# A change to a kernel

A Trainium2 kernel in raw Bass. Each change is traced through the code before it is run; then its result is given, and at the end why.

## The inputs

From the reference program:

~~~python
kernel_name = 'mk_adaln_d2_jaxref_r8_d8c63c'
~~~

The reference program's inputs, by name, type and shape:

~~~text
L0_attn_x: float32 [16, 256, 128]
L0_attn_Wattn: float32 [128, 384]
L0_attn_battn: float32 [384]
L0_attn_Wproj: float32 [128, 128]
L0_attn_bproj: float32 [128]
L0_attn_embk: float32 [128, 8]
L0_attn_embv: float32 [128, 8]
L0_ffn_gate_w: float32 [128, 8]
L0_ffn_c_fc: float32 [8, 128, 512]
L0_ffn_fc_bias: float32 [8, 1, 512]
L0_ffn_c_proj: float32 [8, 512, 128]
L0_ffn_proj_bias: float32 [8, 1, 128]
L0_c: float32 [16, 128]
L0_wmod: float32 [128, 768]
L1_attn_wq: float32 [128, 128]
L1_attn_bq: float32 [128]
L1_attn_wk: float32 [128, 128]
L1_attn_bk: float32 [128]
L1_attn_wv: float32 [128, 128]
L1_attn_bv: float32 [128]
L1_attn_wo: float32 [128, 128]
L1_attn_bo: float32 [128]
L1_attn_wi1: float32 [64, 128]
L1_attn_bi1: float32 [64]
L1_attn_wi2: float32 [1, 64]
L1_attn_bi2: float32 [1]
L1_ffn_Wr: float32 [128, 8]
L1_ffn_br: float32 [8]
L1_ffn_Wi: float32 [8, 128, 512]
L1_ffn_bi: float32 [8, 512]
L1_ffn_Wg: float32 [8, 128, 512]
L1_ffn_bg: float32 [8, 512]
L1_ffn_Wo: float32 [8, 512, 128]
L1_ffn_bo: float32 [8, 128]
L1_ffn_gamma: float32 [8, 128]
L1_ffn_beta: float32 [8, 128]
L1_c: float32 [16, 128]
L1_wmod: float32 [128, 768]
~~~

## The kernel

This version passes the check below. Parts that the changes do not touch are left out, as marked.

~~~python
from contextlib import ExitStack
import concourse.bass as bass
from concourse import mybir
ALU = mybir.AluOpType
ACT = mybir.ActivationFunctionType
AX = mybir.AxisListType
F32 = mybir.dt.float32
I32 = mybir.dt.int32
U32 = mybir.dt.uint32
P = 128
B, T, C, H = 16, 256, 128, 16
HD = C // H
NTOK = B * T
NT = NTOK // P
CH = 512
# ... lines 16 to 23 left out
HALVES = 2 * B
E = 8
def view(ap, offset, dims):
    return bass.AP(ap.tensor, ap.offset + offset, [list(ap.ap[0])] + dims)
def wait(eng, sem, value):
    if isinstance(value, int) and value <= 0:
        return
    eng.wait_ge(sem, value)
def phase_semaphore(nc, k, name):
    sem = nc.alloc_semaphore(name)
# ... lines 34 to 42 left out
        self.eng, self.sem, self.n = eng, sem, 0
# ... lines 44 to 49 left out
        def sb(n, s, dt=F32):
            return ctx.enter_context(nc.sbuf_tensor(n, s, dt))
        def sem(n):
            return phase_semaphore(nc, k, n)
# ... lines 54 to 137 left out
        def sb(n, s, dt=F32):
            return ctx.enter_context(nc.sbuf_tensor(n + name, s, dt))
        def sem(n):
            return phase_semaphore(nc, k, n + name)
        stats = sb("stats", [P, NT, 6])
        moments = sb("moments", [P, NT, 2])
        std, rstd, shift = sb("std", [P, NT]), sb("rstd", [P, NT]), sb("shift", [P, NT])
# ... lines 145 to 151 left out
        turned, stats_ready, var_ready, std_ready = sem("turned"), sem("stats_ready"), sem("var_ready"), sem("std_ready")
# ... lines 153 to 253 left out
GROUPS = H // 4
QUADRANT = 4 * HD
# ... lines 256 to 316 left out
def spread(sp, a, b):
    for z in range(2):
        for t in range(TB):
            at = 64 * z + HD * t
            sp.dma_start(a.q_spread[at:at + HD, b % 2, :, :],
                         bass.AP(a.q_dram.tensor, 64 * z * NTOK + b * T, [[NTOK, HD], [HD * NTOK, 8], [1, T]])
                         ).then_inc(a.spread_in[b % 2], 16)
# ... lines 324 to 332 left out
def rel_project_phase(nc, k, a):
    with ExitStack() as ctx:
        def sem(n):
            return phase_semaphore(nc, k, n)
# ... lines 337 to 339 left out
        q_ready, k_ready, v_ready = sem("q_ready0"), sem("k_ready0"), sem("v_ready0")
# ... lines 341 to 377 left out
        def _(act):
            act.wait_ge(w_in, 48)
            for n in range(NCH):
                act.wait_ge(q_ready, n + 1)
                act.activation(a.qT[:, n * CH:(n + 1) * CH], ps[:, n % 2, :], ACT.Identity,
                               bias=bqk[:, 0:1]).then_inc(q_copied, 1)
# ... lines 384 to 405 left out
def rel_attention_phase(nc, k, a):
    with ExitStack() as ctx:
        def sb(n, s, dt=F32):
            return ctx.enter_context(nc.sbuf_tensor(n, s, dt))
        def sem(n):
            return phase_semaphore(nc, k, n)
        v_diag = sb("v_diag0", [P, 2, 2, H, QUADRANT])
        prob = sb("prob", [P, 2, GROUPS, 2 * T])
        neg_max = sb("neg_max", [P, 2, GROUPS, 2])
        probT = sb("probT", [P, 3, GROUPS, 4, P])
        rel_y = sb("rel_y", [P, 2, 2 * NB, H, 4])
        rden, y_T, upd = sb("rden0", [P, T]), sb("y_T0", [P, 2, T]), sb("upd0", [P, 2, T])
        ps_s = ctx.enter_context(nc.psum_tensor("ps_s", [P, GROUPS, CH], F32))
        ps_t = ctx.enter_context(nc.psum_tensor("ps_t", [P, 2, CH], F32))
        ps_r = ctx.enter_context(nc.psum_tensor("ps_r", [P, CH], F32))
        ps_y = ctx.enter_context(nc.psum_tensor("ps_y", [P, 2, T], F32))
        v_ready, high_clear, low_clear = sem("v_ready"), sem("high_clear"), sem("low_clear")
        score, future_out, maxed, subbed, expd = sem("score"), sem("future_out"), sem("maxed"), sem("subbed"), sem("expd")
        turned, copied, rel_done, rel_masked = sem("turned"), sem("copied"), sem("rel_done"), sem("rel_masked")
        y_done, rden_ready, y_ready, projd, gated, added = (sem(n) for n in ("y_done", "rden_ready", "y_ready", "projd", "gated", "added"))
        block = ctx.enter_context(nc.Block())
        PAIRS = NP * B
        def exists(m):
            return 0 <= m < PAIRS
# ... lines 430 to 453 left out
        def _(pool):
            def values(b):
                wait(pool, y_done, b - 1)
                for ch in range(2):
                    m = pool.tensor_copy(view(v_diag[:, b % 2, ch, 0, :], 0, [[16 * HD, 4], [5 * HD, 4], [1, HD]]),
                                         view(a.v[:, (2 * b + ch) * C:(2 * b + ch + 1) * C], 0, [[QUADRANT, 4], [HD, 4], [1, HD]]))
                m.then_inc(v_ready, 1)
            def add(b):
                pool.wait_ge(gated, b + 1)
                xs = k.xT[:, b * T:(b + 1) * T]
                pool.tensor_tensor(xs, xs, upd[:, b % 2, :], ALU.add).then_inc(added, 1)
# ... lines 465 to 476 left out
        def _(pe):
            def scores(m):
# ... lines 479 to 488 left out
                for s in range(2):
                    for hp in range(2):
                        for i in range(4):
                            for z in range(2):
                                tile = 4 * (2 * j + s) + i
                                at = T + TB * z - TB * tile
                                x = pe.matmul(ps_s[rows(i), 2 * z + hp, s * n:(s + 1) * n],
                                              a.q_rel[64 * z:64 * (z + 1), b % 2, tile, hp, :],
                                              a.e_rel[64 * z:64 * (z + 1), at:at + n], start=False, stop=True,
                                              skip_group_check=True)
                x.then_inc(score, 1)
            def turn(m):
                n = keys(m)
                pe.wait_ge(expd, m + 1)
                t = turns(m)
                for s in range(2):
                    for ch, ks in chunks(m):
                        wait(pe, copied, t - 1)
                        for p in range(GROUPS):
                            at = s * n + ch * P
                            x = pe.transpose(ps_t[0:ks, t % 2, p * P:(p + 1) * P], prob[:, m % 2, p, at:at + ks], k.ident[:, :])
                        x.then_inc(turned, 1)
                        t += 1
# ... lines 512 to 525 left out
            def values(b, half, heads):
# ... lines 527 to 549 left out
            def project(b):
                pe.wait_ge(y_ready, b + 1)
                pe.matmul(ps_y[:, 0, :], a.wproj[:, :], y_T[:, b % 2, :], start=True, stop=True).then_inc(projd, 1)
# ... lines 553 to 572 left out
        def _(dve):
            def shift(m):
# ... lines 575 to 577 left out
                dve.tensor_tensor(edge, edge, view(a.future[:, :, :], 0, [[0, GROUPS], [PAIR, 2], [1, PAIR]]),
                                  ALU.add).then_inc(future_out, 1)
                dve.wait_ge(future_out, m + 1)
                dve.tensor_reduce(neg_max[:, m % 2, :, :], split(ps_s[:, 0, :], m), AX.X, ALU.max, negate=True).then_inc(maxed, 1)
                dve.wait_ge(maxed, m + 1)
                wait(dve, turned, turns(m - 1) if m >= 2 else 0)
                dve.tensor_tensor(split(prob[:, m % 2, 0, :], m), split(ps_s[:, 0, :], m),
                                  view(neg_max[:, m % 2, :, :], 0, [[2, GROUPS], [1, 2], [0, n]]), ALU.add).then_inc(subbed, 1)
            def mask(m):
                b, j = place(m)
                dve.wait_ge(rel_done, m + 1)
                dve.tensor_tensor(rel_y[:, b % 2, 4 * j:4 * j + 4, :, :], ps_r[:, 0:T].rearrange("p (w h t) -> p w h t", w=4, h=H),
                                  view(a.head_mask[:, :], 0, [[0, 4], [0, H], [1, 4]]), ALU.mult).then_inc(rel_masked, 1)
            def normalize(b):
                dve.wait_ge(y_done, b + 1)
                dve.reciprocal(rden[:, :], ps_y[:, 1, :]).then_inc(rden_ready, 1)
                dve.wait_ge(rden_ready, b + 1)
                dve.tensor_tensor(y_T[:, b % 2, :], ps_y[:, 0, :], rden[:, :], ALU.mult).then_inc(y_ready, 1)
            dve.memset(probT[:, 0, :, :, :], 0.0)
            dve.memset(probT[:, 2, :, :, :], 0.0).then_inc(low_clear, 1)
            for m in range(PAIRS + 4):
                b, j = place(m)
                if exists(m):
                    shift(m)
                if exists(m - 2):
                    mask(m - 2)
                if b >= 1 and j == 2:
                    normalize(b - 1)
        @block.scalar
        def _(act):
            def exp(m):
                act.wait_ge(subbed, m + 1)
                p_ = split(prob[:, m % 2, 0, :], m)
                act.activation(p_, p_, ACT.Exp).then_inc(expd, 1)
            def copy(m):
                j = m % NP
                t = turns(m)
                for s in range(2):
                    for ch, ks in chunks(m):
                        act.wait_ge(turned, t + 1)
                        act.activation(probT[0:ks, store(m, ch), :, (2 * j + s) % 4, :],
                                       ps_t[0:ks, t % 2, :].rearrange("p (g c) -> p g c", g=GROUPS), ACT.Copy).then_inc(copied, 1)
                        t += 1
            def gate(b):
                act.wait_ge(projd, b + 1)
                wait(act, added, b - 1)
                act.activation(upd[:, b % 2, :], ps_y[:, 0, :], ACT.Identity, scale=k.mod[:, 0, 2, b:b + 1],
                               bias=a.gate_bias[:, b:b + 1]).then_inc(gated, 1)
            act.wait_ge(low_clear, 1)
            for m in range(PAIRS + 4):
                b, j = place(m)
                if exists(m - 1):
                    copy(m - 1)
                if j == 3 and b >= 1:
                    gate(b - 1)
# ... lines 633 to 639 stand in the diff
    w_rows, wi1_rows, bq, bi1, bi2, wi2, bkv = a.w_rows, a.wi1_rows, a.bq, a.bi1, a.bi2, a.wi2, a.bkv
    def column(name, n):
        return d[name].rearrange("(p o) -> p o", o=1)[0:n, :]
    def beside(block):
        @block.sync
        def _(sp):
            for i, name in enumerate(("wq", "wk", "wv", "wo")):
                sp.dma_start(w_rows[:, i, :], d["L1_attn_" + name]).then_inc(w_in, 16)
            sp.dma_start(wi1_rows[:, :], d["L1_attn_wi1"]).then_inc(w_in, 16)
            sp.dma_start(bq[:, :], column("L1_attn_bq", P), allow_slow_non_contiguous=True).then_inc(w_in, 16)
            sp.dma_start(a.bo[:, :], column("L1_attn_bo", P), allow_slow_non_contiguous=True).then_inc(w_in, 16)
            sp.dma_start(bi1[:, :], column("L1_attn_bi1", C // 2), allow_slow_non_contiguous=True).then_inc(w_in, 16)
            sp.dma_start(wi2[:, :], d["L1_attn_wi2"].rearrange("o p -> p o"), allow_slow_non_contiguous=True).then_inc(w_in, 16)
            sp.dma_start(bi2[:, :], bass.AP(d["L1_attn_bi2"].tensor, 0, [[0, P], [1, 1]]),
                         allow_slow_non_contiguous=True).then_inc(w_in, 16)
            for i, name in enumerate(("bk", "bv")):
                sp.dma_start(bkv[:, i * C:(i + 1) * C],
                             bass.AP(d["L1_attn_" + name].tensor, 0, [[0, P], [1, C]])).then_inc(w_in, 16)
        @block.gpsimd
        def _(pool):
            step = Chain(pool, pool_step)
# ... lines 661 to 678 stand in the diff
def sparse_project_phase(nc, k, a):
    with ExitStack() as ctx:
        def sb(n, s, dt=F32):
            return ctx.enter_context(nc.sbuf_tensor(n, s, dt))
        def sem(n):
            return phase_semaphore(nc, k, n)
        w_in, const_ready, before = a.w_in, a.const_ready, a.before
        w_rows, wi1_rows, bq, bi1, bi2, wi2, bkv = a.w_rows, a.wi1_rows, a.bq, a.bi1, a.bi2, a.wi2, a.bkv
        w_T = sb("w_T1", [P, 3 * C])
        wi1_T = sb("wi1_T", [P, C // 2])
        wi2_rep = sb("wi2_rep", [C // 2, P])
        hid = sb("hid1", [C // 2, 2, CH])
        imp_row = sb("imp_row", [P, NTOK])
        imp_col = sb("imp_col", [P, NT])
        compared = sb("compared", [P, 4, 2, T])
        above = sb("above", [P, NT])
        tied = sb("tied", [P, NT])
        ps = ctx.enter_context(nc.psum_tensor("ps_proj1", [P, 8, CH], F32))
        w_turned, w_copied, wi2_ready = sem("w_turned1"), sem("w_copied1"), sem("wi2_ready")
        q_ready, kv_ready, hid_ready, imp_ready = sem("q_ready1"), sem("kv_ready1"), sem("hid_ready1"), sem("imp_ready1")
        q_copied, kv_copied, hid_copied, imp_copied = sem("q_copied1"), sem("kv_copied1"), sem("hid_copied1"), sem("imp_copied1")
        turned, col_ready, ranked = sem("imp_turned"), sem("col_ready"), sem("ranked")
        block = ctx.enter_context(nc.Block())
        @block.tensor
        def _(pe):
            pe.wait_ge(w_in, 16 * 12)
            for i in range(4):
                pe.transpose(ps[:, 0, i * C:(i + 1) * C], w_rows[:, i, :], k.ident[:, :])
            pe.transpose(ps[:, 1, 0:C // 2], wi1_rows[:, :], k.ident[0:C // 2, 0:C // 2]).then_inc(w_turned, 1)
            pe.wait_ge(w_copied, 3)
            pe.wait_ge(wi2_ready, 1)
            for n in range(NCH + 2):
                if n < NCH:
                    h = k.hT[:, n * CH:(n + 1) * CH]
# ... lines 713 to 715 left out
                    pe.matmul(ps[:, n % 2, :], w_T[:, 0:C], h, start=True, stop=True).then_inc(q_ready, 1)
# ... lines 717 to 730 left out
                if n >= 2:
# ... lines 732 to 737 left out
                    m.then_inc(turned, 1)
        @block.scalar
        def _(act):
            act.wait_ge(w_turned, 1)
            act.activation(w_T[:, :], ps[:, 0, 0:3 * C], ACT.Copy).then_inc(w_copied, 1)
            act.activation(a.wo_T[:, :], ps[:, 0, 3 * C:4 * C], ACT.Copy).then_inc(w_copied, 1)
            act.activation(wi1_T[:, :], ps[:, 1, 0:C // 2], ACT.Copy).then_inc(w_copied, 1)
            for n in range(NCH + 1):
                if n < NCH:
                    act.wait_ge(hid_ready, n + 1)
                    wait(act, imp_ready, n - 1)
                    act.activation(hid[:, n % 2, :], ps[0:C // 2, 4, :], ACT.Relu, bias=bi1[:, 0:1]).then_inc(hid_copied, 1)
                if n >= 1:
                    act.wait_ge(imp_ready, n)
                    act.activation(imp_row[:, (n - 1) * CH:n * CH], ps[:, 5, :], ACT.Identity, bias=bi2[:, 0:1]).then_inc(imp_copied, 1)
        @block.vector
        def _(dve):
            dve.wait_ge(w_in, 16 * 12)
            dve.tensor_scalar(wi2_rep[:, :], k.ones[0:C // 2, :], wi2[:, 0:1], None, ALU.mult).then_inc(wi2_ready, 1)
            dve.tensor_scalar(a.gate_bias[:, :], k.mod[:, 1, 2, :], a.bo[:, 0:1], None, ALU.mult)
            for n in range(NCH + 2):
                if n < NCH:
                    dve.wait_ge(q_ready, n + 1)
                    dve.tensor_scalar(a.qT[:, n * CH:(n + 1) * CH], ps[:, n % 2, :], bq[:, 0:1], QK_SCALE,
                                      ALU.add, ALU.mult).then_inc(q_copied, 1)
                    for g in range(2):
                        u = 2 * n + g
                        dve.wait_ge(kv_ready, u + 1)
                        dve.tensor_tensor(a.kv[:, 2 * u:2 * u + 2, :], ps[:, 2 + u % 2, :].rearrange("p (j c) -> p j c", j=2),
                                          view(bkv[:, :], 0, [[0, 2], [1, 2 * C]]), ALU.add).then_inc(kv_copied, 1)
                if n >= 2:
                    c = n - 2
                    dve.wait_ge(turned, c + 1)
# ... lines 771 to 775 left out
                    dve.nop(nofuse=True)
                    for j in range(4):
                        t = 4 * c + j
                        row = imp_row[:, t // 2 * T:(t // 2 + 1) * T]
                        dve.tensor_scalar(compared[:, j, 0, :], row, imp_col[:, t:t + 1], 0.0, ALU.is_gt, ALU.add,
                                          accum_out=above[:, t:t + 1])
                        m = dve.scalar_tensor_tensor(out=compared[:, j, 1, :], in0=row, scalar=imp_col[:, t:t + 1],
                                                     in1=before[:, t % 2, :], op0=ALU.is_equal, op1=ALU.mult,
                                                     accum_out=tied[:, t:t + 1])
                    m.then_inc(ranked, 1)
            dve.wait_ge(ranked, NCH)
            dve.tensor_tensor(a.rank[:, :], above[:, :], tied[:, :], ALU.add)
def sparse_attention_phase(nc, k, a):
    with ExitStack() as ctx:
        def sb(n, s, dt=F32):
            return ctx.enter_context(nc.sbuf_tensor(n, s, dt))
# ... lines 792 to 1047 stand in the diff
            return ctx.enter_context(nc.sbuf_tensor(n, s, dt))
        a = Place()
# ... lines 1050 to 1056 stand in the diff
            k.hT = tb("hT1", [P, NTOK])
            a.w_rows = tb("w_rows1", [P, 4, C])
            a.wi1_rows, a.wi2, a.bi2 = tb("wi1_rows", [C // 2, C]), tb("wi2", [C // 2, 1]), tb("bi2", [P, 1])
            a.bq, a.bi1, a.bkv = tb("bq1", [P, 1]), tb("bi1", [C // 2, 1]), tb("bkv1", [P, 2 * C])
            a.before = tb("before", [P, 2, T])
            norm_phase(nc, k, "_n10", 1, 0, sparse_tables(nc, d, k, a))
            sparse_project_phase(nc, k, a)
        sparse_attention_phase(nc, k, a)
TOPK = 2
FF = 4 * C
FK = FF // P
# ... lines 1068 to 1072 left out
KT = TOPK * NT
def route_tables(nc, k, r, name, gate_w, gate_b, weights):
# ... lines 1075 to 1078 left out
    def beside(block):
        @block.sync
        def _(sp):
            sp.dma_start(r.w[:, :], gate_w).then_inc(r.w_in, 16)
            if gate_b is not None:
                sp.dma_start(r.bias[:, :], bass.AP(gate_b.tensor, 0, [[0, P], [1, E]])).then_inc(r.w_in, 16)
            for f, (_, b) in enumerate(weights.fc):
                sp.dma_start(r.fc_biases[:, :, f, :], b.rearrange("e (p f) -> p e f", p=P)).then_inc(r.tables_in, 16)
            for i, t in enumerate(weights.rows):
                sp.dma_start(r.out_rows[:, i, :, :], bass.AP(t.tensor, 0, [[0, P], [1, E * C]])).then_inc(r.tables_in, 16)
# ... lines 1089 to 1093 left out
        def _(pool):
            step = Chain(pool, pool_step)
            def count(out, pattern, base=0, channel_multiplier=0):
                step(pool.iota(out, pattern, base=base, channel_multiplier=channel_multiplier,
                               allow_small_or_imprecise_dtypes=True))
            step(pool.memset(r.earlier[:, :], 1.0))
            step(pool.affine_select(out=r.earlier[:, :], in_=r.earlier[:, :], compare_op=ALU.is_gt, fill=0.0, base=0,
                                    pattern=[[1, P]], channel_multiplier=-1))
            count(r.prio[:, :], [[-1, E]], base=E)
            count(r.steps[:, :, :], [[0, E], [XS, MAXT]])
            count(r.lane[:, :], [[1, P]])
            count(r.column[:, :], [[1, SC]])
            count(r.choice_id[:, :], [[P, KT]], base=1, channel_multiplier=1)
            count(r.slot_id[:, :], [[P, SC]], base=TOPK * NTOK + 1, channel_multiplier=1)
            count(r.tile_no[:, :, :], [[1, XTILES], [0, E]])
            pool.sem_inc(r.const_ready, 1)
    return beside
def route_phase(nc, k, r, name, biased, capacity):
    with ExitStack() as ctx:
        def sb(n, s, dt=F32):
            return ctx.enter_context(nc.sbuf_tensor(n + name, s, dt))
        def sem(n):
            return phase_semaphore(nc, k, n + name)
# ... lines 1117 to 1119 left out
        top = sb("top", [P, TOPK, NT])
        best = sb("best", [P, NT])
        gap = sb("gap", [P, NT])
        total = sb("total", [P, KT, E])
        upto = sb("upto", [P, KT, E])
        rank = sb("rank_e", [P, KT, E])
# ... lines 1126 to 1131 left out
        slot = sb("slot_f", [P, KT])
# ... lines 1133 to 1140 left out
        bias, prio, earlier, steps, tile_no = r.bias, r.prio, r.earlier, r.steps, r.tile_no
# ... lines 1142 to 1252 left out
def expert_phase(nc, k, r, name, weights, gated):
# ... lines 1254 to 1256 left out
    with ExitStack() as ctx:
        def sb(n, s, dt=F32):
            return ctx.enter_context(nc.sbuf_tensor(n + name, s, dt))
        def sem(n):
            return phase_semaphore(nc, k, n + name)
# ... lines 1262 to 1273 left out
        ps_o = ctx.enter_context(nc.psum_tensor("ps_o" + name, [P, 2, CH], F32))
        if gated:
# ... lines 1276 to 1280 left out
            exponent_ready, var_ready, inv_ready = sem("exponent_ready"), sem("var_ready"), sem("inv_ready")
# ... lines 1282 to 1287 left out
        g_ready, out_ready, out_read, y_ready = sem("g_ready"), sem("out_ready"), sem("out_read"), sem("y_ready")
# ... lines 1289 to 1291 left out
        def exists(j):
            return not isinstance(j, int) or 0 <= j < XTILES
        def tiles(eng, step, first=0, last=XTILES):
# ... lines 1295 to 1309 left out
            def step(i, s):
                j = UNROLL * i + s
                wait(sp, out_ready, j - UNROLL + 1)
                e = sp.value_load(r.expert[0:1, bass.ds(j, 1)], min_val=0, max_val=E - 1)
                for f, (w, _) in enumerate(weights.fc):
                    sp.dma_start(fc[:, s, f, :], w[bass.ds(e, 1), :, :].rearrange("o p f -> (o p) f")).then_inc(w_in[s], 16)
                sp.dma_start(proj[:, s, :, :], weights.proj[bass.ds(e, 1), :, :].rearrange("o (p f) c -> (o p) f c", p=P)).then_inc(w_in[s], 16)
                sp.dma_start(fc_bias[:, s, :], fc_biases[:, bass.ds(e, 1), :, :]).then_inc(w_in[s], 16)
            tiles(sp, step)
        @block.tensor
        def _(pe):
            def first_layer(i, s):
                n = UNROLL * i + s + 1
                slot, count = ring(i, s, 1)
# ... lines 1324 to 1332 left out
            def turn(i, s):
                n = UNROLL * i + s + 2
                slot, count = ring(i, s, 2)
                pe.wait_ge(x_in[slot], 32 * count)
                wait(pe, x_copied, n)
                for h in range(2):
                    m = pe.transpose(ps_x[:, h * P:(h + 1) * P], x_rows[:, slot, h, :], k.ident[:, :])
                m.then_inc(x_turned, 1)
# ... lines 1341 to 1348 left out
            def step(i, s):
                j = UNROLL * i + s
                if exists(j + 1):
                    first_layer(i, s)
                if exists(j + 2):
                    turn(i, s)
                if exists(j):
                    second_layer(j, s)
            tiles(pe, step, first=-2)
        @block.scalar
        def _(act):
            def step(i, s):
                n = UNROLL * i + s + 1
                if exists(n):
                    slot, _ = ring(i, s, 1)
                    for g in range(2):
                        for l in range(nf):
# ... lines 1366 to 1368 left out
                            for f in (2 * g, 2 * g + 1):
                                m = act.activation(out[:, slot % 2, f, :], ps_h[:, l, g, f % 2, :],
                                                   ACT.Tanh if l else ACT.Gelu, scale=0.5 if l else 1.0,
                                                   bias=fc_bias[:, slot, l * FK + f:l * FK + f + 1])
# ... lines 1373 to 1385 left out
            def gate(n, slot, g):
                dve.wait_ge(act_ready, 4 * n + 2 * g + 2)
                a1 = act1[:, slot, 2 * g:2 * g + 2, :]
                dve.scalar_tensor_tensor(out=a1, in0=act2[:, slot, 2 * g:2 * g + 2, :], scalar=1.0, in1=a1,
                                         op0=ALU.add, op1=ALU.mult).then_inc(g_ready, 1)
# ... lines 1391 to 1428 left out
            def normalize(i, s, gamma, beta):
                j = UNROLL * i + s
                dve.wait_ge(inv_ready, j + 1)
                y_free(i, s)
                for h in range(2):
                    m = dve.scalar_tensor_tensor(out=y[:, s, h, :], in0=cen[:, s % 2, h, :], scalar=moments[:, s % 2, h, 0:1],
                                                 in1=gamma, op0=ALU.subtract, op1=ALU.mult)
                m.then_inc(scaled, 1)
                dve.wait_ge(scaled, j + 1)
                for h in range(2):
                    m = dve.scalar_tensor_tensor(out=y[:, s, h, :], in0=y[:, s, h, :], scalar=inv_std[:, s % 2, h:h + 1],
                                                 in1=beta, op0=ALU.mult, op1=ALU.add)
                m.then_inc(y_ready, 1)
# ... lines 1442 to 1466 left out
            def gather(j, slot):
                pool.wait_ge(token_ready, 1 if isinstance(j, int) and j < UNROLL else j - UNROLL + 2)
                pool.nop(nofuse=True)
                for h in range(2):
                    pool.indirect_dma_start(out=x_rows[:, slot, h, :], out_offset=None, in_=k.h_dram,
                                            in_offset=bass.IndirectOffsetOnAxis(ap=token_now[:, slot, h:h + 1], axis=0)).then_inc(x_in[slot], 16)
# ... lines 1473 to 1496 left out
def combine_phase(nc, k, r, name, layer):
    with ExitStack() as ctx:
        def sb(n, s, dt=F32):
            return ctx.enter_context(nc.sbuf_tensor(n + name, s, dt))
        def sem(n):
            return phase_semaphore(nc, k, n + name)
        got = sb("got", [P, TOPK, NT, C])
        part = sb("part", [P, 2, 4, C])
        both = sb("both", [P, 2, 4, C])
        ps = ctx.enter_context(nc.psum_tensor("ps_comb" + name, [P, 2, CH], F32))
        rows_in = [sem(f"rows_in{n}_") for n in range(NCH)]
        part_ready, both_ready, turned, added = sem("part_ready"), sem("both_ready"), sem("turned"), sem("added")
# ... lines 1509 to 1553 left out
        def sb(n, s, dt=F32):
            return ctx.enter_context(nc.sbuf_tensor(n + name, s, dt))
# ... lines 1556 to 1591 left out
        turned, copied_dve, copied_act, stored = (phase_semaphore(nc, k, n) for n in ("out_turned", "copied_dve", "copied_act", "out_stored"))
# ... lines 1593 to 1620 left out
        def sb(n, s, dt=F32):
            return ctx.enter_context(nc.sbuf_tensor(n, s, dt))
        k = Place()
        k.semaphores = []
        k.ident, k.ones, k.eps = sb("ident", [P, P]), sb("ones", [P, P]), sb("eps", [P, 1])
        k.mod = sb("mod", [P, 2, 6, B])
        k.xT = sb("xT", [P, NTOK])
# ... lines 1628 to 1638 left out
        def sb(n, s, dt=F32):
            return ctx.enter_context(nc.sbuf_tensor(n, s, dt))
# ... lines 1641 to 1646 left out
        a.qT, a.kT, a.v = sb("qT0", [P, NTOK]), sb("kT0", [P, NTOK]), sb("v0", [P, NT * C])
        a.ev, a.e_rel = sb("ev", [P, T * HD]), sb("e_rel", [P, 3 * P])
        a.wproj, a.bproj, a.gate_bias = sb("wproj0", [P, C]), sb("bproj0", [P, 1]), sb("gate_bias0", [P, B])
        a.head_mask, a.t_mask = sb("head_mask", [P, 4]), sb("t_mask", [P, TB])
# ... lines 1651 to 1688 left out
~~~

## The check

Each version is built for the chip and then run in the instruction-level simulator with its race detector on. The run must end, and the outputs must be finite and agree with the reference within bounds. A version can fail by a data race, a semaphore race, a deadlock, NaN or inf, wrong values, a read of memory that it has not written, or a refusal by the build. The simulator fills memory that was never written with NaN and refuses most reads of bytes that still belong to an earlier tile.

## Change 1, to the kernel above

~~~diff
--- before.py
+++ after.py
@@ -633,7 +633,6 @@
                 if exists(m):
                     exp(m)
 KEPT = max(1, int(T * 0.3))
-PARTS = ((0, 6), (6, 6), (12, 4))
 def sparse_tables(nc, d, k, a):
     a.w_in, a.const_ready, pool_step = (phase_semaphore(nc, k, n) for n in ("w_in1", "const_ready3", "pool_step3"))
     w_in, const_ready, before = a.w_in, a.const_ready, a.before
@@ -661,18 +660,13 @@
             step(pool.memset(before[:, :, :], 1.0))
             step(pool.affine_select(out=before[:, :, :], in_=before[:, :, :], compare_op=ALU.is_gt, fill=0.0, base=0,
                                     pattern=[[P, 2], [-1, T]], channel_multiplier=1))
-            m = a.group_mask[:, :, :]
-            step(pool.memset(m, 1.0))
-            step(pool.affine_select(out=m, in_=m, compare_op=ALU.is_ge, fill=0.0, base=0,
-                                    pattern=[[-HD, 4], [1, 4 * HD]], channel_multiplier=0))
-            step(pool.affine_select(out=m, in_=m, compare_op=ALU.is_ge, fill=0.0, base=HD - 1,
-                                    pattern=[[HD, 4], [-1, 4 * HD]], channel_multiplier=0))
-            m = a.head_mask[:, :]
-            step(pool.memset(m, 1.0))
-            step(pool.affine_select(out=m, in_=m, compare_op=ALU.is_ge, fill=0.0, base=0,
-                                    pattern=[[-HD, H]], channel_multiplier=1))
-            step(pool.affine_select(out=m, in_=m, compare_op=ALU.is_ge, fill=0.0, base=HD - 1,
-                                    pattern=[[HD, H]], channel_multiplier=-1))
+            step(pool.memset(a.head_mask[:, :], 1.0))
+            for p in range(4):
+                m = a.head_mask[4 * HD * p:4 * HD * (p + 1), :]
+                step(pool.affine_select(out=m, in_=m, compare_op=ALU.is_ge, fill=0.0, base=0,
+                                        pattern=[[-HD, 4]], channel_multiplier=1))
+                step(pool.affine_select(out=m, in_=m, compare_op=ALU.is_ge, fill=0.0, base=HD - 1,
+                                        pattern=[[HD, 4]], channel_multiplier=-1))
             pool.iota(a.places[:, :], [[1, KEPT]], base=0, channel_multiplier=0,
                       allow_small_or_imprecise_dtypes=True).then_inc(const_ready, 1)
     return beside
@@ -792,256 +786,195 @@
         def sem(n):
             return phase_semaphore(nc, k, n)
         select = sb("select", [P, 2, 2, KEPT])
-        kv_kept = sb("kv_kept", [KEPT, 2, 2 * C])
-        k_diag = sb("k_diag", [P, 2, H * KEPT])
-        v_diag = sb("v_diag", [KEPT, 2, H, 4 * HD])
-        q_now = sb("q_now", [P, 2, T])
-        prob = sb("prob1", [P, 4, H, KEPT])
-        top = sb("top1", [P, 4, H])
-        den = sb("den1", [P, 4, H])
-        rden = sb("rden1", [P, 4, H])
-        probT = sb("probT1", [KEPT, 2, CH])
-        y_T = sb("y_T1", [P, 2, P])
-        upd = sb("upd1", [P, 2, P])
-        ps_s = ctx.enter_context(nc.psum_tensor("ps_s1", [P, 3, CH], F32))
+        k_diag = sb("k_diag", [P, 2, 4, KEPT])
+        v_diag = sb("v_diag", [KEPT, 3, H, 4 * HD])
+        prob = sb("prob1", [P, 2, 4, 4, KEPT])
+        neg_max = sb("neg_max1", [P, 2, 4, 4])
+        probT = sb("probT1", [KEPT, 2, 4, 4, T])
+        row_sum, row_inv = sb("row_sum1", [P, 2, 2, H]), sb("row_inv1", [P, 2, 2, H])
+        inv_wide, inv_y = sb("inv_wide1", [P, 2, 2, H, HD]), sb("inv_y1", [P, T])
+        y_T, upd = sb("y_T1", [P, 2, T]), sb("upd1", [P, 2, T])
+        ps_s = ctx.enter_context(nc.psum_tensor("ps_s1", [P, 4, CH], F32))
+        ps_t = ctx.enter_context(nc.psum_tensor("ps_t1", [P, 2, CH], F32))
+        ps_y = ctx.enter_context(nc.psum_tensor("ps_y1", [P, 2, T], F32))
         ps_g = ctx.enter_context(nc.psum_tensor("ps_g1", [P, CH], F32))
-        ps_t = ctx.enter_context(nc.psum_tensor("ps_t1", [P, 2, CH], F32))
-        ps_y = ctx.enter_context(nc.psum_tensor("ps_y1", [P, CH], F32))
-        ps_o = ctx.enter_context(nc.psum_tensor("ps_o1", [P, CH], F32))
-        selected, gathered, kept, k_turned = sem("selected"), sem("gathered"), sem("kept"), sem("k_turned")
-        k_ready, v_ready, q_ready = sem("k_ready4"), sem("v_ready4"), sem("q_ready4")
-        score, maxed, shifted, expd, summed = sem("score1"), sem("maxed1"), sem("shifted1"), sem("expd1"), sem("summed1")
-        rden_ready, probs, turned, turned_out = sem("rden1_ready"), sem("probs1"), sem("turned1"), sem("turned_out1")
-        pv, y_out, projd, gated, added = sem("pv1"), sem("y_out1"), sem("projd1"), sem("gated1"), sem("added1")
+        selected, gathered, k_ready, v_ready = sem("selected"), sem("gathered"), sem("k_ready4"), sem("v_ready4")
+        score, maxed, subbed, expd, summed = (sem(n) for n in ("score1", "maxed1", "subbed1", "expd1", "summed1"))
+        turned, copied, inv_ready, inv_spread = (sem(n) for n in ("turned1", "copied1", "inv_ready1", "inv_spread1"))
+        y_done, inv_copied, y_ready, projd = (sem(n) for n in ("y_done1", "inv_copied1", "y_ready1", "projd1"))
+        gated, added, cleared = sem("gated1"), sem("added1"), sem("cleared1")
         block = ctx.enter_context(nc.Block())
-        def exists(w):
-            return not isinstance(w, int) or 0 <= w < HALVES
-        def pairs(eng, step):
-            def body(i):
-                for s in range(4):
-                    step(4 * i + s, 2 * i + s // 2, s)
-            body(-1)
-            body(0)
-            with eng.Fori(1, B // 2 - 1) as i:
-                body(i)
-            body(B // 2 - 1)
+        k_at, v_at = 0, P
+        ROUNDS = 2 * B
+        def exists(m):
+            return 0 <= m < ROUNDS
+        def group(p):
+            return slice(4 * HD * p, 4 * HD * (p + 1))
         @block.tensor
         def _(pe):
-            def scores(w, b, s, part):
-                first, count = PARTS[part]
-                if part == 0:
-                    pe.wait_ge(k_ready, b + 1)
-                    pe.wait_ge(q_ready, b + 1)
-                if part < 2:
-                    wait(pe, shifted, 2 * w + part - 1)
-                else:
-                    wait(pe, expd, 3 * w)
-                pe.matmul(ps_s[:, part, 0:count * KEPT], q_now[:, s // 2, (s % 2) * P:(s % 2 + 1) * P],
-                          k_diag[:, s // 2, first * KEPT:(first + count) * KEPT], start=True, stop=True).then_inc(score, 1)
-            def turn(w, s, g):
-                pe.wait_ge(probs, 3 * w + (1, 2, 2, 3)[g])
-                wait(pe, turned_out, 4 * w + g - 1)
-                for h in range(4):
-                    m = pe.transpose(ps_t[0:KEPT, g % 2, h * P:(h + 1) * P], prob[:, s, 4 * g + h, :], k.ident[:, :])
-                m.then_inc(turned, 1)
-            def values(w, b, s, g):
-                pe.wait_ge(turned_out, 4 * w + g + 1)
-                if g == 0:
-                    pe.wait_ge(v_ready, b + 1)
-                    wait(pe, y_out, w - 1)
-                pe.nop(nofuse=True)
-                for h in range(4):
-                    m = pe.matmul(ps_y[4 * HD * g:4 * HD * (g + 1), (s % 2) * P:(s % 2 + 1) * P],
-                                  v_diag[:, s // 2, 4 * g + h, :], probT[:, g % 2, h * P:(h + 1) * P],
-                                  start=h == 0, stop=h == 3)
-                m.then_inc(pv, 1)
-            def project(w, s):
-                pe.wait_ge(y_out, w + 1)
-                wait(pe, gated, w)
-                pe.matmul(ps_o[:, 0:P], a.wo_T[:, :], y_T[:, s % 2, :], start=True, stop=True).then_inc(projd, 1)
-            def step(w, b, s):
-                nb = b + 2
-                ahead = exists(2 * nb)
-                if ahead and s % 2 == 1:
-                    pe.wait_ge(kept, nb + 1)
-                    pe.transpose(ps_g[:, 2 * C:2 * C + KEPT], kv_kept[:, s // 2, 0:C],
-                                 k.ident[0:KEPT, 0:KEPT]).then_inc(k_turned, 1)
-                now, nxt = exists(w), exists(w + 2)
-                ns = (s + 2) % 4
-                if now:
-                    turn(w, s, 0)
-                if nxt:
-                    scores(w + 2, b + 1, ns, 0)
-                if now:
-                    turn(w, s, 1)
-                    values(w, b, s, 0)
-                if nxt:
-                    scores(w + 2, b + 1, ns, 1)
-                if now:
-                    turn(w, s, 2)
-                    values(w, b, s, 1)
-                if ahead and s % 2 == 0:
-                    pe.wait_ge(selected, nb + 1)
-                    wait(pe, kept, nb)
-                    wait(pe, k_ready, nb)
-                    pe.nop(nofuse=True)
-                    for ch in range(2):
-                        m = pe.matmul(ps_g[0:KEPT, 0:2 * C], select[:, s // 2, ch, :],
-                                      a.kv[:, bass.ds(2 * nb + ch, 1), :], start=ch == 0, stop=ch == 1)
-                    m.then_inc(gathered, 1)
-                if nxt:
-                    scores(w + 2, b + 1, ns, 2)
-                if now:
-                    turn(w, s, 3)
-                    values(w, b, s, 2)
-                if exists(w - 1) and exists(w):
-                    project(w - 1, s + 1)
-                if now:
-                    values(w, b, s, 3)
-            pairs(pe, step)
-            project(HALVES - 1, HALVES - 1)
+            def gather(b):
+                pe.wait_ge(selected, b + 1)
+                wait(pe, k_ready, b)
+                wait(pe, v_ready, b)
+                for ch in range(2):
+                    pe.matmul(ps_g[:, k_at:k_at + KEPT], a.kv[:, 2 * b + ch, 0:C], select[:, b % 2, ch, :],
+                              start=ch == 0, stop=ch == 1)
+                for ch in range(2):
+                    m = pe.matmul(ps_g[0:KEPT, v_at:v_at + C], select[:, b % 2, ch, :], a.kv[:, 2 * b + ch, C:2 * C],
+                                  start=ch == 0, stop=ch == 1)
+                m.then_inc(gathered, 1)
+            def scores(m):
+                b, u = m // 2, m % 2
+                pe.wait_ge(k_ready, b + 1)
+                wait(pe, subbed, m)
+                for p in range(4):
+                    x = pe.matmul(ps_s[:, p, 0:4 * KEPT], a.qT[group(p), b * T + u * P:b * T + (u + 1) * P],
+                                  k_diag[group(p), b % 2, :, :], start=True, stop=True)
+                x.then_inc(score, 1)
+            def turn(m, groups):
+                pe.wait_ge(expd, m + 1)
+                for p in groups:
+                    t = 4 * m + p
+                    wait(pe, copied, t - 1)
+                    for h in range(4):
+                        x = pe.transpose(ps_t[0:KEPT, t % 2, h * P:(h + 1) * P], prob[:, m % 2, p, h, :], k.ident[:, :])
+                    x.then_inc(turned, 1)
+            def values(b, heads):
+                pe.wait_ge(copied, 8 * (b + 1))
+                pe.wait_ge(v_ready, b + 1)
+                wait(pe, gated, b)
+                for h in heads:
+                    for p in range(4):
+                        pe.matmul(ps_y[group(p), 0, :], v_diag[:, b % 3, 4 * p + h, :], probT[:, b % 2, p, h, :],
+                                  start=h == 0, stop=h == 3, skip_group_check=True)
+            def denominators(b):
+                pe.wait_ge(inv_spread, b + 1)
+                for u in range(2):
+                    x = pe.transpose(ps_y[:, 1, u * P:(u + 1) * P], inv_wide[:, b % 2, u, :, :], k.ident[:, :])
+                x.then_inc(y_done, 1)
+            def project(b):
+                pe.wait_ge(y_ready, b + 1)
+                pe.matmul(ps_y[:, 0, :], a.wo_T[:, :], y_T[:, b % 2, :], start=True, stop=True).then_inc(projd, 1)
+            gather(0)
+            for m in range(ROUNDS + 3):
+                b, u = m // 2, m % 2
+                if exists(m):
+                    scores(m)
+                if u == 0 and b + 1 < B:
+                    gather(b + 1)
+                if exists(m - 1):
+                    turn(m - 1, (0, 1))
+                if u == 0 and b >= 2:
+                    project(b - 2)
+                if u == 1 and 1 <= b <= B:
+                    values(b - 1, (0, 1))
+                if exists(m - 1):
+                    turn(m - 1, (2, 3))
+                if u == 1 and 1 <= b <= B:
+                    values(b - 1, (2, 3))
+                    denominators(b - 1)
         @block.vector
         def _(dve):
-            def largest(w, s, part):
-                first, count = PARTS[part]
-                r = slice(first, first + count)
-                scores = ps_s[:, part, 0:count * KEPT].rearrange("p (h r) -> p h r", h=count)
-                dve.wait_ge(score, 3 * w + part + 1)
-                dve.tensor_reduce(top[:, s, r], scores, AX.X, ALU.max, negate=part == 2).then_inc(maxed, 1)
-            def shift(w, s, part):
-                first, count = PARTS[part]
-                r = slice(first, first + count)
-                scores = ps_s[:, part, 0:count * KEPT].rearrange("p (h r) -> p h r", h=count)
-                largest(w, s, part)
-                dve.wait_ge(maxed, 3 * w + part + 1)
-                wait(dve, turned, 4 * w - 12)
-                dve.tensor_tensor(prob[:, s, r, :], scores, view(top[:, s, r], 0, [[1, count], [0, KEPT]]),
-                                  ALU.subtract).then_inc(shifted, 1)
-            def total(w, s, part):
-                first, count = PARTS[part]
-                r = slice(first, first + count)
-                dve.wait_ge(expd, 3 * w + part + 1)
-                if part < 2:
-                    dve.tensor_reduce(den[:, s, r], prob[:, s, r, :], AX.X, ALU.add).then_inc(summed, 1)
-                    dve.wait_ge(summed, 2 * w + part + 1)
-                dve.reciprocal(rden[:, s, r], den[:, s, r]).then_inc(rden_ready, 1)
-            def step(w, b, s):
-                nb = b + 2
-                nxt, ns = exists(w + 2), (s + 2) % 4
-                if s % 2 == 1 and exists(2 * nb):
-                    dve.wait_ge(k_turned, nb + 1)
-                    wait(dve, score, 6 * (nb - 1))
-                    dve.tensor_tensor(k_diag[:, s // 2, :].rearrange("p (h r) -> p h r", h=H),
-                                      view(ps_g[:, 2 * C:2 * C + KEPT], 0, [[0, H], [1, KEPT]]),
-                                      view(a.head_mask[:, :], 0, [[1, H], [0, KEPT]]), ALU.mult).then_inc(k_ready, 1)
-                if s % 2 == 0 and exists(2 * nb):
-                    wait(dve, gathered, nb - 1)
-                    dve.nop(nofuse=True)
-                    for ch in range(2):
-                        m = dve.tensor_scalar(select[:, s // 2, ch, :], a.places[:, :],
-                                              a.rank[:, bass.ds(2 * nb + ch, 1)], None, ALU.is_equal)
-                    m.then_inc(selected, 1)
-                if nxt:
-                    shift(w + 2, ns, 0)
-                if exists(w + 1):
-                    total(w + 1, (s + 1) % 4, 2)
-                if nxt:
-                    shift(w + 2, ns, 1)
-                    total(w + 2, ns, 0)
-                    largest(w + 2, ns, 2)
-                    total(w + 2, ns, 1)
-                if exists(w - 1) and exists(w):
-                    add(w - 1, s + 1)
-            def add(w, s):
-                dve.wait_ge(gated, w + 1)
-                xs = k.xT[:, bass.ds(w * P, P)]
-                dve.tensor_tensor(xs, xs, upd[:, s % 2, :], ALU.add).then_inc(added, 1)
-            pairs(dve, step)
-            add(HALVES - 1, HALVES - 1)
+            def spread(b):
+                dve.wait_ge(gathered, b + 1)
+                dve.tensor_tensor(k_diag[:, b % 2, :, :], view(ps_g[:, :], k_at, [[0, 4], [1, KEPT]]),
+                                  view(a.head_mask[:, :], 0, [[1, 4], [0, KEPT]]), ALU.mult).then_inc(k_ready, 1)
+            def shift(m):
+                s = view(ps_s[:, 0, :], 0, [[CH, 4], [KEPT, 4], [1, KEPT]])
+                dve.wait_ge(score, m + 1)
+                dve.tensor_reduce(neg_max[:, m % 2, :, :], s, AX.X, ALU.max, negate=True).then_inc(maxed, 1)
+                dve.wait_ge(maxed, m + 1)
+                wait(dve, turned, 4 * (m - 1))
+                dve.tensor_tensor(prob[:, m % 2, :, :, :], s, view(neg_max[:, m % 2, :, :], 0, [[4, 4], [1, 4], [0, KEPT]]),
+                                  ALU.add).then_inc(subbed, 1)
+            def row_sums(m):
+                dve.wait_ge(expd, m + 1)
+                dve.tensor_reduce(row_sum[:, m // 2 % 2, m % 2, :], prob[:, m % 2, :, :, :].rearrange("p g h r -> p (g h) r"),
+                                  AX.X, ALU.add).then_inc(summed, 1)
+            def invert(b):
+                dve.wait_ge(summed, 2 * (b + 1))
+                dve.reciprocal(row_inv[:, b % 2, :, :], row_sum[:, b % 2, :, :]).then_inc(inv_ready, 1)
+            def normalize(b):
+                dve.wait_ge(y_done, b + 1)
+                dve.tensor_copy(inv_y[:, :], ps_y[:, 1, :]).then_inc(inv_copied, 1)
+                dve.wait_ge(inv_copied, b + 1)
+                dve.tensor_tensor(y_T[:, b % 2, :], ps_y[:, 0, :], inv_y[:, :], ALU.mult).then_inc(y_ready, 1)
+            spread(0)
+            for m in range(ROUNDS + 3):
+                b, u = m // 2, m % 2
+                if u == 0 and b >= 2:
+                    normalize(b - 2)
+                if exists(m):
+                    shift(m)
+                if exists(m - 1):
+                    row_sums(m - 1)
+                if u == 0 and 1 <= b <= B:
+                    invert(b - 1)
+                if u == 0 and b + 1 < B:
+                    spread(b + 1)
         @block.scalar
         def _(act):
-            def exp(w, s, part):
-                first, count = PARTS[part]
-                if part < 2:
-                    act.wait_ge(shifted, 2 * w + part + 1)
-                    p = prob[:, s, first:first + count, :]
-                    act.activation(p, p, ACT.Exp).then_inc(expd, 1)
-                else:
-                    act.wait_ge(maxed, 3 * w + part + 1)
-                    wait(act, turned, 4 * w - 12)
-                    for h in range(count):
-                        m = act.activation(prob[:, s, first + h, :], ps_s[:, part, h * KEPT:(h + 1) * KEPT], ACT.Exp,
-                                           bias=top[:, s, first + h:first + h + 1],
-                                           accum_out=den[:, s, first + h:first + h + 1])
-                    m.then_inc(expd, 1)
-            def copy(w, s, g):
-                act.wait_ge(turned, 4 * w + g + 1)
-                wait(act, pv, 4 * w + g - 1)
-                act.activation(probT[:, g % 2, :], ps_t[0:KEPT, g % 2, :], ACT.Copy).then_inc(turned_out, 1)
-            def gate(w, b, s):
-                act.wait_ge(projd, w + 1)
-                wait(act, added, w - 1)
-                act.nop(nofuse=True)
-                act.activation(upd[:, s % 2, :], ps_o[:, 0:P], ACT.Identity, scale=k.mod[:, 1, 2, bass.ds(b, 1)],
-                               bias=a.gate_bias[:, bass.ds(b, 1)]).then_inc(gated, 1)
-            def step(w, b, s):
-                nb = b + 2
-                now, nxt, ns = exists(w), exists(w + 2), (s + 2) % 4
-                if now:
-                    copy(w, s, 0)
-                if exists(w + 1):
-                    exp(w + 1, (s + 1) % 4, 2)
-                if now:
-                    copy(w, s, 1)
-                if nxt:
-                    exp(w + 2, ns, 0)
-                if now:
-                    copy(w, s, 2)
-                if s % 2 == 0 and exists(2 * nb):
-                    act.wait_ge(gathered, nb + 1)
-                    wait(act, v_ready, nb - 1)
-                    act.activation(kv_kept[:, s // 2, :], ps_g[0:KEPT, 0:2 * C], ACT.Copy).then_inc(kept, 1)
-                if now:
-                    copy(w, s, 3)
-                if nxt:
-                    exp(w + 2, ns, 1)
-                if exists(w - 1) and exists(w):
-                    gate(w - 1, b - (1 - s % 2), s + 1)
-                if now:
-                    act.wait_ge(pv, 4 * w + 4)
-                    wait(act, projd, w - 1)
-                    act.activation(y_T[:, s % 2, :], ps_y[:, (s % 2) * P:(s % 2 + 1) * P], ACT.Copy).then_inc(y_out, 1)
-            pairs(act, step)
-            gate(HALVES - 1, B - 1, HALVES - 1)
+            def split_values(b):
+                act.wait_ge(k_ready, b + 1)
+                act.activation(view(v_diag[:, b % 3, 0, :], 0, [[16 * HD, 4], [5 * HD, 4], [1, HD]]),
+                               view(ps_g[0:KEPT, :], v_at, [[4 * HD, 4], [HD, 4], [1, HD]]), ACT.Copy).then_inc(v_ready, 1)
+            def exp(m):
+                act.wait_ge(subbed, m + 1)
+                p_ = prob[:, m % 2, :, :, :]
+                act.activation(p_, p_, ACT.Exp).then_inc(expd, 1)
+            def copy(m, groups):
+                b, u = m // 2, m % 2
+                for p in groups:
+                    t = 4 * m + p
+                    act.wait_ge(turned, t + 1)
+                    act.activation(probT[:, b % 2, p, :, u * P:(u + 1) * P],
+                                   ps_t[0:KEPT, t % 2, :].rearrange("p (h q) -> p h q", h=4), ACT.Copy).then_inc(copied, 1)
+            def gate(b):
+                act.wait_ge(projd, b + 1)
+                wait(act, added, b - 1)
+                act.activation(upd[:, b % 2, :], ps_y[:, 0, :], ACT.Identity, scale=k.mod[:, 1, 2, b:b + 1],
+                               bias=a.gate_bias[:, b:b + 1]).then_inc(gated, 1)
+            act.wait_ge(cleared, 1)
+            split_values(0)
+            for m in range(ROUNDS + 3):
+                b, u = m // 2, m % 2
+                if exists(m - 1):
+                    copy(m - 1, (0, 1))
+                if u == 0 and b >= 2:
+                    gate(b - 2)
+                if exists(m - 1):
+                    copy(m - 1, (2, 3))
+                if exists(m):
+                    exp(m)
+                if u == 0 and b + 1 < B:
+                    split_values(b + 1)
         @block.gpsimd
         def _(pool):
-            def step(w, b, s):
-                nb = b + 2
-                if s % 2 == 0 and exists(2 * (b + 1)):
-                    slot = (s // 2 + 1) % 2
-                    pool.wait_ge(kept, b + 2)
-                    wait(pool, pv, 8 * b)
-                    pool.nop(nofuse=True)
-                    pool.tensor_tensor(view(v_diag[:, slot, 0, :], 0, [[16 * HD, 4], [4 * HD, 4], [1, 4 * HD]]),
-                                       view(kv_kept[:, slot, C:2 * C], 0, [[4 * HD, 4], [0, 4], [1, 4 * HD]]),
-                                       view(a.group_mask[:, 0, :], 0, [[0, 4], [4 * HD, 4], [1, 4 * HD]]),
-                                       ALU.mult).then_inc(v_ready, 1)
-                if s % 2 == 1 and exists(2 * nb):
-                    wait(pool, score, 6 * (nb - 1))
-                    pool.nop(nofuse=True)
-                    pool.tensor_copy(q_now[:, s // 2, :], a.qT[:, bass.ds(nb * T, T)]).then_inc(q_ready, 1)
-                if exists(w + 1):
-                    normalize(w + 1, (s + 1) % 4, 2)
-                if exists(w + 2):
-                    normalize(w + 2, (s + 2) % 4, 0)
-                    normalize(w + 2, (s + 2) % 4, 1)
-            def normalize(w, slot, part):
-                first, count = PARTS[part]
-                r = slice(first, first + count)
-                pool.wait_ge(rden_ready, 3 * w + part + 1)
-                pool.tensor_tensor(prob[:, slot, r, :], prob[:, slot, r, :],
-                                   view(rden[:, slot, r], 0, [[1, count], [0, KEPT]]), ALU.mult).then_inc(probs, 1)
-            pairs(pool, step)
+            def choose(b):
+                wait(pool, gathered, b - 1)
+                for ch in range(2):
+                    m = pool.tensor_scalar(select[:, b % 2, ch, :], a.places[:, :], a.rank[:, 2 * b + ch:2 * b + ch + 1], None,
+                                           ALU.is_equal)
+                m.then_inc(selected, 1)
+            def widen(b):
+                pool.wait_ge(inv_ready, b + 1)
+                wait(pool, y_done, b - 1)
+                pool.tensor_copy(inv_wide[:, b % 2, :, :, :].rearrange("p u h e -> p (u h) e"),
+                                 view(row_inv[:, b % 2, 0, :], 0, [[1, 2 * H], [0, HD]])).then_inc(inv_spread, 1)
+            def add(b):
+                pool.wait_ge(gated, b + 1)
+                xs = k.xT[:, b * T:(b + 1) * T]
+                pool.tensor_tensor(xs, xs, upd[:, b % 2, :], ALU.add).then_inc(added, 1)
+            choose(0)
+            pool.memset(v_diag[:, :, :, :], 0.0).then_inc(cleared, 1)
+            choose(1)
+            for b in range(B + 2):
+                if b >= 1 and b + 1 < B:
+                    choose(b + 1)
+                if 1 <= b <= B:
+                    widen(b - 1)
+                if b >= 2:
+                    add(b - 2)
 def layer1_attention(nc, d, k):
     with ExitStack() as ctx:
         def sb(n, s, dt=F32):
@@ -1050,7 +983,7 @@
         a.qT, a.kv = sb("qT1", [P, NTOK]), sb("kv1", [P, NT, 2 * C])
         a.wo_T, a.bo, a.gate_bias = sb("wo_T", [P, C]), sb("bo1", [P, 1]), sb("gate_bias1", [P, B])
         a.rank, a.places = sb("rank", [P, NT]), sb("places", [P, KEPT])
-        a.group_mask, a.head_mask = sb("group_mask", [KEPT, 4, 4 * HD]), sb("head_mask1", [P, H])
+        a.head_mask = sb("head_mask1", [P, 4])
         with ExitStack() as early:
             def tb(n, s):
                 return early.enter_context(nc.sbuf_tensor(n, s, F32))
~~~

### Trace

1. The diff, hunk by hunk.
- Hunk 1 removes `PARTS`.
- Hunk 2 drops the `group_mask` build and rebuilds `a.head_mask` as [128, 4], per 32-partition block.
- Hunk 3 rewrites `sparse_attention_phase`: new `k_diag`, `v_diag` (3 slots), `prob`, `neg_max`, `probT`, `row_sum`, `row_inv`, `inv_wide`, `inv_y`; PSUM `ps_s` 4 banks, `ps_t` 2, `ps_y` 1, `ps_g` 1; new semaphores; unrolled loops over m = 0..34.
- Hunk 4 removes `a.group_mask` and shrinks `a.head_mask`.

2. Space. PSUM is 4+2+1+1 = 8 banks, which fits. With KEPT = 76, a score output has 304 columns, under 512. `probT` takes 2·16·256·4 = 32768 B per partition, `prob` 9728 B, `v_diag` 6144 B. The SBUF total cannot be formed from the printed lines.

3. `head_mask`. The selects keep x − 8h ≥ 0 and 7 + 8h − x ≥ 0, meant with x local to the block. The Trainium skill does not say whether `channel_multiplier` counts from the slice start, so this stays open. `Chain` is left out.

4. `ps_g`, one bank. `gather` has two groups, columns 0..75 and then 128..255. The second `start` clears bits after the first group has finished (matmuls complete in program order); data stays. DVE `spread(b)` waits on `gathered ≥ b+1`; ACT `split_values(b)` waits on `k_ready ≥ b+1`, so the two readers never overlap. `gather(b+1)` waits on `k_ready` and `v_ready` ≥ b+1 before overwriting. Ordered.

5. Inputs from earlier phases. `a.rank` is written by DVE at the end of `sparse_project_phase` without an increment and is now read by `pool` in `choose(0)`. `a.places` and `a.head_mask` are read without a `const_ready` wait, as printed before the change too. The block-exit ordering is not printed. `select[b%2]`: `choose(b)` waits on `gathered ≥ b−1`, which covers gather(b−2), the last reader of that slot.

6. `k_diag[b%2]`. The old `wait(dve, score, ...)` is gone. Can `spread(b+1)` overwrite the slot while batch b−1's scores read it? At m = 2b, `shift(2b)` has already waited on `score ≥ 2b+1`; rounds 2b−2 and 2b−1 are covered.

7. `v_diag[b%3]`. `split_values(b+1)` at m = 2b reuses the slot of batch b−2. `gate(b−2)` in the same iteration waited on `projd ≥ b−1`, and project(b−2) follows values(b−2) on PE. `act.wait_ge(cleared, 1)` orders the memset before the first write. The off-diagonal zeros stay.

8. `ps_s`. `scores(m)` waits on `subbed ≥ m`, the last DVE read of round m−1. The four matmuls take operands at partitions 0, 32, 64, 96, so four row tiles, and write banks p = 0..3. The Trainium skill, "PSUM — Partial Sum Buffer", forbids different row tiles in one bank at once; here the banks are distinct.

9. `ps_t` and `probT`. `turn` waits on `copied ≥ t−1` before reusing bank t%2; `copy` waits on `turned ≥ t+1`. Does copy(2b) overwrite `probT[b%2]` under values(b−2)? values(b−2) is issued at m = 2b−1, turn(2b) at m = 2b+1, later on PE, so `turned` covers it. `values(b)` waits on `copied ≥ 8(b+1)`, the copy with t = 8b+7.

10. `ps_y`, one bank. values(b): h = 0 starts each quadrant group(p), h = 1..3 accumulate; zero regions are per quadrant, and the `turn` between uses `ps_t`. `denominators` writes columns 256..511 after the groups end. It is preceded by `wait(pe, gated, b)`, and gate(b−1) follows normalize(b−1) through `y_ready` and `projd`. normalize waits on `y_done`, project on `y_ready`, gate on `projd`. Each vector instruction takes one PSUM input. No two engines overlap in the bank.

11. Deadlock check, steady state b = 1..2. PE at m = 3: values(0) needs `copied ≥ 8`, from ACT at m = 2. denominators(0) needs widen(0), which needs invert(0) at DVE m = 2, after row_sums(1), needing `expd ≥ 2` from ACT m = 1. Pool at b = 1 first runs choose(2), needing `gathered ≥ 1`. gather(2) at PE m = 2 needs `v_ready ≥ 2`: split_values(1) at ACT m = 0, needing spread(1) at DVE m = 0. At m = 4, DVE normalize(0) needs `y_done ≥ 1` from PE m = 3; PE runs scores(4), gather(3), turn(3), project(0). gather(3) needs choose(3) at pool b = 2, after widen(0), and `v_ready ≥ 3` from ACT m = 2. ACT gate(0) waits on project(0), which needs nothing later from ACT. At the end, m = 33 runs values(15), m = 34 runs project(15) and gate(15), pool b = 17 runs add(15). No cycle.

12. `prob[m%2]`, reuse against ACT and PE. `shift(m)` waits on `turned ≥ 4(m−1)`, covering round m−2's transposes; those followed `expd ≥ m−1`. exp(m) waits on `subbed`. Both engines are ordered.

13. `prob[m%2]`, reuse on DVE. row_sums(m−2) reads the slot in iteration m−1; `shift(m)` overwrites it in iteration m. Is there a semaphore path from that read to the write? For odd m, say 3: iteration 2 runs row_sums(1), then invert(0) waits on `summed ≥ 2`, so the write in shift(3) is covered. For even m, say 2: iteration 1 runs shift(1), then row_sums(0), reading `prob[:, 0]`, with no `invert` since u = 1. Iteration 2 has no normalize (b = 1), and shift(2) waits on `score ≥ 3`, `maxed ≥ 3`, `turned ≥ 4`. `score ≥ 3` depends on `subbed ≥ 2`, issued before row_sums(0). `turned ≥ 4` depends on ACT only. The wait on `summed` comes later, in invert(0). For m = 4, the `y_done` of normalize(0) depends on invert(0), reaching only as far as row_sums(1), not row_sums(2); its wait on `inv_copied`, raised after row_sums(2) on DVE, does cover it.

14. Does `maxed ≥ 3` close it? The reduce that raises it is a later DVE instruction than row_sums(0). The Trainium skill, "PSUM — Partial Sum Buffer", calls the vector queue strict FIFO, and completion of a later instruction on it precedes the write. The old code relied on the same shape: `total` read `prob` and pool's `normalize` overwrote it only after `rden_ready`. That one, however, had `summed` waits. Here the order rests on the self-wait on `maxed`, raised by an instruction issued after the read on the same in-order engine. The skill page "VectorE: DVE Perf Modes" states that one intervening DVE op or a semaphore removes the same-engine hazard, and both stand here. Closed, with that reservation.

15. Remaining same-engine reuse. `row_sum[b%2]` is rewritten at row_sums(2b+4); normalize(b) has waited on `y_done ≥ b+1`, downstream of invert(b). `row_inv[b%2]` is rewritten by invert(b+2) after normalize(b+1), downstream of widen(b+1) and thus widen(b). `inv_wide` has `wait(pool, y_done, b − 1)`. `inv_y` is rewritten after `y_done`, downstream of `gated`. `neg_max[m%2]`: scores(m) waited on `subbed ≥ m`. `upd` has `wait(act, added, b − 1)`.

16. Values. After the transpose, partition 8·head+e of `ps_y[:, 1]` holds that head's inverse sum for query u·128+q, matching rows 32p+8h+e of `ps_y[:, 0]`. The `v_diag` offsets 128p+40h place head 4p+h at column 8h. Consistent.

17. Weighing. No certain fault was found. The riskiest access is the overwrite of `prob[:, 0]` in shift(2) after row_sums(0), closed only by `dve.wait_ge(maxed, m + 1)`. Next come the open mask indexing and the unformed SBUF total. The forecast is a pass, with a reported data race the likeliest alternative.

Verdict before the run: it passes the check (chance of passing: 62 in 100).

### Result

The version passed the check. It also gave the right result on a Trainium2 chip.

## Why change 1 passed

A near version failed with a data race:

~~~text
PsumBankConflict: PSUM bank conflict (core 0): Activation READ(ps_g1) and the earlier DVE READ(ps_g1) both use PSUM bank 7, partitions 0-31, and nothing orders them: the earlier instruction is DVE instruction #1022 and engine Activation is only synchronized with DVE instructions through #1021.
Prior Instruction I-15591 : DVE TensorTensor wait:S[gathered]>=1 out=[dt.float32@k_diag_set:[[608, 128], [1, 304]]] in=[dt.float32@ps_g1_set:[[512, 128], [0, 4], [1, 76]], dt.float32@head_mask1_set:[[4, 128], [1, 4], [0, 76]]] op=AluOpType.mult  update:S[k_ready4]++1
[cut]
~~~

From that version to this one:

~~~diff
--- before.py
+++ after.py
@@ -916,5 +916,5 @@
         def _(act):
             def split_values(b):
-                act.wait_ge(gathered, b + 1)
+                act.wait_ge(k_ready, b + 1)
                 act.activation(view(v_diag[:, b % 3, 0, :], 0, [[16 * HD, 4], [5 * HD, 4], [1, HD]]),
                                view(ps_g[0:KEPT, :], v_at, [[4 * HD, 4], [HD, 4], [1, HD]]), ACT.Copy).then_inc(v_ready, 1)
~~~

The tightest place is `ps_g`, one PSUM bank holding two results: keys in columns 0..75 and values in columns 128..255. Two engines read it after each `gather`, DVE in `spread` and ScalarE in `split_values`.

The rule comes from the Trainium skill, "PSUM — Partial Sum Buffer": two engines on one bank and quadrant at once collide, reads against reads and disjoint columns included. The message applies the same rule.

`act.wait_ge(k_ready, b + 1)` keeps it right. `k_ready` is raised by the `tensor_tensor` of `spread(b)` on completion, and that instruction first waited on `gathered`, so the one wait gives ScalarE both the data and a free bank. The next `gather` waits on `k_ready` and `v_ready` before writing again.

The near version had `act.wait_ge(gathered, b + 1)`, which releases both readers on the same increment. Its message names I-15591, the write of `k_diag` from `ps_g1` under `gathered>=1`, which is `spread(0)`. The Activation instruction is cut from the message; it is likely `split_values(0)`, the only ScalarE reader of `ps_g` in the phase. Both cover partitions 0-31 of bank 7. The near version on a chip: not run.

The trace in hindsight. Step 4 decided it; step 17 ranked the `prob` overwrite above `ps_g`, where the near version broke.

Step 13, "`turned ≥ 4` depends on ACT only": `scores(1)` precedes `turn(0)` on PE and waits on DVE's `subbed ≥ 1`; that still does not cover `row_sums(0)`.

Step 14, "the same shape": the old overwrite was by `pool`, cross-engine, behind `rden_ready`. "removes the same-engine hazard": the page says so of read-after-write; this is write-after-read.

Steps 2, 3 and 5 rested on what is not printed (SBUF total, `Chain`, block exit). The build and correct values settle the space and the mask indexing; the race detector accepted the `maxed` wait and the read of `a.rank`.

To carry over. When a change lets ScalarE and VectorE read one PSUM bank, even in disjoint columns, check that the second reader is ordered after the first reader's completion (as `gate` follows `normalize` through `y_ready` and `projd`), and not only after the matmul that both read, wherever their partitions share a quadrant.
